# A change to a kernel

A Trainium2 kernel in raw Bass. Each change is traced through the code before it is run; then its result is given, and at the end why.

## The inputs

From the reference program:

~~~python
kernel_name = 'mk_gnn_resnorm_d4_gnn_r32_29bca6'
~~~

The reference program's inputs, by name, type and shape:

~~~text
x: float32 [3125, 128]
src: int32 [100000]
dst: int32 [100000]
edge_attr_32: float32 [100000, 32]
edge_attr_64: float32 [100000, 64]
edge_weight: float32 [100000]
L0_gnn_msg_w1: float32 [320, 128]
L0_gnn_msg_b1: float32 [128]
L0_gnn_ln1_g: float32 [128]
L0_gnn_ln1_b: float32 [128]
L0_gnn_msg_w2: float32 [128, 128]
L0_gnn_msg_b2: float32 [128]
L0_gnn_upd_w1: float32 [256, 128]
L0_gnn_upd_b1: float32 [128]
L0_gnn_ln2_g: float32 [128]
L0_gnn_ln2_b: float32 [128]
L0_gnn_upd_w2: float32 [128, 128]
L0_gnn_upd_b2: float32 [128]
L1_gnn_beta: float32 [1]
L1_gnn_eps: float32 [1]
L2_gnn_W1: float32 [160, 256]
L2_gnn_b1: float32 [256]
L2_gnn_g1: float32 [256]
L2_gnn_be1: float32 [256]
L2_gnn_W2: float32 [256, 128]
L2_gnn_b2: float32 [128]
L2_gnn_Wu: float32 [256, 128]
L2_gnn_bu: float32 [128]
L2_gnn_gu: float32 [128]
L2_gnn_beu: float32 [128]
L3_gnn_W: float32 [128, 256]
L3_gnn_b: float32 [128]
~~~

## The kernel

This version passes the check below. Parts that the changes do not touch are left out, as marked.

~~~python
import concourse.bass as bass
from concourse import mybir
from contextlib import ExitStack
P = 128
N = 3125
NBLK = 25
NPAD = NBLK * P
DUMMY = NPAD - 1
E = 100000
NCH = 784
EP = NCH * P
CB = 4
NBAT = NCH // CB
NG = NBAT // 2
GE = 2 * CB * P
# ... lines 16 to 23 stand in the diff
EPS = 1e-5
F32 = mybir.dt.float32
BF16 = mybir.dt.bfloat16
I32 = mybir.dt.int32
ALU = mybir.AluOpType
ACT = mybir.ActivationFunctionType
AX = mybir.AxisListType.X
class Queues:
    def __init__(self, nc, ctx, prefix="s_"):
        self.nc, self.ctx = nc, ctx
        self.q = {n: [] for n in ("pe", "dve", "act", "pool", "sp")}
        self.seen = {n: {} for n in self.q}
# ... lines 36 to 43 left out
    def wait(self, eng, after):
        for tok in after:
            if tok is None:
                continue
            if isinstance(tok, list):
                self.wait(eng, tok)
                continue
            name, v = tok
            if self.seen[eng].get(name, 0) < v:
                self.seen[eng][name] = v
                s = self.sems[name]
                self.q[eng].append(lambda e, s=s, v=v: e.wait_ge(s, v))
    def op(self, eng, fn, *after):
        self.wait(eng, after)
        name = self.own[eng]
        self.count[name] += 1
        s = self.sems[name]
        self.q[eng].append(lambda e: fn(e).then_inc(s, 1))
        return (name, self.count[name])
    def dma(self, eng, name, fn, *after):
        self.wait(eng, after)
        self.count[name] += 16
        s = self.sems[name]
        self.q[eng].append(lambda e: fn(e).then_inc(s, 16))
        return (name, self.count[name])
    def dma_either(self, eng, name, cond, yes, no, *after):
        self.wait(eng, after)
# ... lines 71 to 79 left out
    def branch(self, other, cond):
        for eng, q in self.q.items():
            def go(e, eng=eng, sub=list(other.q[eng])):
                with e.If(cond(eng)):
                    for f in sub:
                        f(e)
            q.append(go)
    def barrier(self):
        toks = [(n, c) for n, c in self.count.items() if c]
        for eng in self.q:
            self.wait(eng, toks)
class Arena:
    def __init__(self, t, words):
        self.t, self.words, self.at = t, words, 0
    def reset(self):
        self.at = 0
    def get(self, *shape, dt=F32):
        n = 1
        for s in shape:
            n *= s
        w = n if dt != BF16 else (n + 1) // 2
        w = (w + 7) // 8 * 8
        assert self.at + w <= self.words, (self.at, w)
        v = self.t[:, self.at:self.at + w]
        self.at += w
        if dt != F32:
            v = v.bitcast(dt)
        v = v[:, 0:n]
        if len(shape) == 2:
            v = v.rearrange("p (a b) -> p a b", b=shape[1])
        if len(shape) == 3:
            v = v.rearrange("p (a b c) -> p a b c", b=shape[1], c=shape[2])
        return v
def build(nc, A, out):
    with ExitStack() as ctx:
        Q = Queues(nc, ctx)
        op, dma = Q.op, Q.dma
        def sb(name, shape, dt=F32):
            return ctx.enter_context(nc.sbuf_tensor(name, [P] + shape, dt))
        def dram(name, shape, dt=F32):
            return nc.dram_tensor(name, shape, dt).ap()
        AW = 40400
        arena = Arena(sb("arena", [AW]), AW)
        PS = ctx.enter_context(nc.psum_tensor("PS", [P, 4096], F32))
        def bank(i, n=512):
            return PS[:, 512 * i:512 * i + n]
        ident = sb("ident", [P])
        ltri = sb("ltri", [P])
        iotaf = sb("iotaf", [P])
        pcol = sb("pcol", [1])
        nodeid = sb("nodeid", [NBLK])
        onesF = sb("onesF", [P])
        xn = sb("xn", [NBLK, P])
        srcF = sb("srcF", [NCH])
        srcI = sb("srcI", [NCH], I32)
        dstF = sb("dstF", [NCH])
        loF = sb("loF", [NCH])
        hiF = sb("hiF", [NCH])
        idxG = sb("idxG", [NCH], I32)
        wcol = sb("wcol", [NG])
        d0I = sb("d0I", [NG], I32)
        flag = sb("flag", [2], I32)
        eF = sb("eF", [NCH])
        beta = sb("beta", [1])
        epsc = sb("epsc", [1])
        endI = sb("endI", [NBLK], I32)
        deg = sb("deg", [NBLK])
        has = sb("has", [NBLK])
        Mx = sb("Mx", [NBLK])
        Sx = sb("Sx", [NBLK])
        small = sb("small", [16, NBLK])
        W1ab = sb("W1ab", [2 * P])
        We = sb("We", [2 * P])
        cols = sb("cols", [8])
        wA = sb("wA", [2 * P])
        wB = sb("wB", [2 * P])
# ... lines 156 to 161 stand in the diff
        sF = dram("sF", (EP,))
# ... lines 163 to 169 stand in the diff
        Rs = dram("Rs", (EP, 99))
        eTs = dram("eTs", (96, EP))
        srt = dram("srt", (3, EP + 1))
        S32 = dram("S32", (P, EP), BF16)
        T0 = dram("T0", (NPAD, 2 * P))
        T1 = dram("T1", (NPAD, XW))
        T2 = dram("T2", (NPAD, 2 * P))
        T3 = dram("T3", (NPAD, P))
        tabs = [dram(f"tab{k}", (TR, XW)) for k in range(KT)]
        H0 = dram("H0", (EP, P))
        H1 = dram("H1", (EP, P))
        H2 = dram("H2", (EP, 2 * P))
        H3 = dram("H3", (EP, P))
        s_ld = Q.sem("s_ld")
        s_st = Q.sem("s_st")
        s_init = Q.sem("s_init")
        s_g = Q.sem("s_g")
        def row(v, n):
            return v.rearrange("(a n) -> a n", a=1).to_broadcast([P, n])
        state = {"last": None}
        def step(eng, fn):
            state["last"] = op(eng, fn, state["last"])
            return state["last"]
        def load(fns, eng="sp", sem=s_ld):
            for fn in fns:
                tok = dma(eng, sem, fn, state["last"])
            state["last"] = [state["last"], tok]
            return tok
        op("pool", lambda e: e.memset(ident[:, :], 0.0))
        op("pool", lambda e: e.memset(ltri[:, :], 1.0))
        op("pool", lambda e: e.memset(onesF[:, :], 1.0))
        op("pool", lambda e: e.iota(iotaf[:, :], [[1, P]], base=0, channel_multiplier=0,
                                    allow_small_or_imprecise_dtypes=True))
        op("pool", lambda e: e.iota(pcol[:, :], [[0, 1]], base=NPAD, channel_multiplier=1,
                                    allow_small_or_imprecise_dtypes=True))
        a = op("pool", lambda e: e.iota(nodeid[:, :], [[P, NBLK]], base=0, channel_multiplier=1,
# ... lines 206 to 208 left out
        a = op("pool", lambda e: e.affine_select(out=ltri[:, :], in_=ltri[:, :], compare_op=ALU.is_gt, fill=0.0,
                                                 base=0, pattern=[[-1, P]], channel_multiplier=1), a)
        state["last"] = a
# ... lines 212 to 217 left out
        PN = PS[:, 0:NPAD].rearrange("p (b f) -> p b f", f=P)
        def center(w, n, parts, c):
# ... lines 220 to 222 left out
            step("dve", lambda e: e.tensor_scalar(w, w, small[0:parts, 7, c:c + 1], None, ALU.subtract))
# ... lines 224 to 230 left out
        def product(pairs):
            def go(e):
                for b in range(NBLK):
                    for i, (t, w) in enumerate(pairs):
# ... lines 235 to 237 left out
        def table(xT, w, width, T, big, bias=None):
            for b0 in range(0, NBLK, 13):
                nb_ = min(13, NBLK - b0)
                def go(e, b0=b0, nb_=nb_):
                    for b in range(nb_):
                        ins = e.matmul(PS[:, b * width:(b + 1) * width], xT[:, b0 + b, :], w, start=True, stop=True)
                    return ins
                step("pe", go)
                if bias is None:
                    step("act", lambda e, b0=b0, nb_=nb_: e.activation(
                        flat(big)[:, b0 * width:(b0 + nb_) * width], PS[:, 0:nb_ * width], ACT.Copy))
                else:
                    step("dve", lambda e, b0=b0, nb_=nb_: e.tensor_tensor(
                        big[:, b0:b0 + nb_, :], PS[:, 0:nb_ * width].rearrange("p (b f) -> p b f", f=width),
                        bc(bias, nb_), ALU.add))
            load([lambda e: e.dma_start(T.rearrange("(b p) d -> p b d", p=P), big)])
# ... lines 254 to 270 left out
        def rstd_of(v, rs, n):
            step("dve", lambda e: e.tensor_scalar(v, v, 1.0 / n, EPS, ALU.mult, ALU.add))
            state["last"] = rsqrt(v, rs, small[:, 14, :], small[:, 15, :], state["last"])
# ... lines 274 to 280 left out
        def ln_plain(y, sq):
            step("dve", lambda e: e.tensor_reduce(small[:, 8, :], y, AX, ALU.add))
            step("dve", lambda e: e.tensor_scalar(small[:, 8, :], small[:, 8, :], 1.0 / P, None, ALU.mult))
            step("dve", lambda e: e.tensor_tensor(y, y, bf(small[:, 8, :]), ALU.subtract))
# ... lines 285 to 288 left out
        def gather_ends(H, w, dst):
            load([lambda e, b=b: e.indirect_dma_start(
                out=dst[:, b, :], out_offset=None, in_=H,
                in_offset=bass.IndirectOffsetOnAxis(ap=endI[:, b:b + 1], axis=0)) for b in range(NBLK)],
                "pool", s_g)
        ring_sems = {}
        def ring(name, n):
            if name not in ring_sems:
                ring_sems[name] = [Q.sem(f"{name}{i}") for i in range(n)]
            return ring_sems[name]
        def gather(sems, b, T, idx, dst, *after):
            s = sems[b % len(sems)]
            for c in range(CB):
                tok = dma("pool", s, lambda e, c=c: e.indirect_dma_start(
                    out=dst[:, c, :], out_offset=None, in_=T,
                    in_offset=bass.IndirectOffsetOnAxis(ap=idx[:, CB * b + c:CB * b + c + 1], axis=0)), *after)
            return tok
        def pipeline(stages):
            last = max(lag for lag, _ in stages)
            for i in range(NBAT + last):
# ... lines 309 to 316 left out
        o_sem, tab_sem = ring("so", 3), ring("tb", KT)
# ... lines 318 to 323 left out
        def grow(v, g):
            return row(v[g * GE:(g + 1) * GE], GE)
# ... lines 326 to 334 left out
        def backend2(b, nh, psB, s, Ob, H):
# ... lines 336 to 344 left out
            put("so", b, dma("sp", o_sem[b % 3], lambda e: e.dma_start(
                H[b * CB * P:(b + 1) * CB * P, :].rearrange("(c p) f -> p c f", p=P), Ob[b % 3]), g0("O", b)))
        def rows_load(b, rowsR, R, n=4):
            if b % 2 == 0:
                g = b // 2
                put("kR", g, dma("sp", k_sem[g % n], lambda e: e.dma_start(rowsR[g % n], grow(R, g)),
# ... lines 351 to 354 left out
        def sort_by_destination(dI, dFt, sFt, wI, dPf):
            L = Queues(nc, ctx, "f_")
            s_l, s_k, s_r = L.sem("f_l"), L.sem("f_k"), L.sem("f_r")
            for eng in Q.q:
                Q.wait(eng, [state["last"]])
                Q.q[eng].append(lambda e, eng=eng: unsorted.update(
                    {eng: e.value_load(flag[0:1, 1:2], min_val=0, max_val=EP)}))
# ... lines 362 to 377 left out
            l = L.dma("sp", s_l, lambda e: e.dma_start(keyR.rearrange("(p j) -> p j", j=NCH), keyI), l)
            col = keyI.bitcast(F32)
            loop_sem = L.sem("f_loop")
            for w in range(8):
                k = L.dma("sp", s_k, lambda e, w=w: e.dma_start(
                    keys.bitcast(I32), row(keyR[w * KW:(w + 1) * KW], KW)), l, z)
                L.wait("dve", [k])
                def count(e, w=w):
                    s = L.sems[loop_sem]
                    with e.Fori(0, NCH) as j:
                        e.tensor_scalar(jk, keys, col[:, bass.ds(j, 1)], 0.0, ALU.is_lt, ALU.add,
                                        accum_out=rk[:, bass.ds(j, 1)]).then_inc(s, 1)
# ... lines 390 to 393 left out
                L.wait("dve", [z])
# ... lines 395 to 400 left out
            L.barrier()
# ... lines 402 to 404 left out
            with nc.allow_non_contiguous_dma(reason="edge features beside each other"):
                for q in range(NCH // J):
                    j0, r = q * J, R[q % 2]
                    a = L.dma("sp", rl[q % 2][0], lambda e, r=r, j0=j0: e.dma_start(
                        r[:, :, 0:64], A["ea64"].rearrange("(p j) f -> p j f", j=NCH)[:, j0:j0 + J, :]), done.get(q - 2))
                    b = L.dma("sp", rl[q % 2][1], lambda e, r=r, j0=j0: e.dma_start(
                        r[:, :, 64:96], A["ea32"].rearrange("(p j) f -> p j f", j=NCH)[:, j0:j0 + J, :]), done.get(q - 2))
                    def lists(e, r=r, j0=j0):
                        e.tensor_copy(r[:, :, 96], dFt[:, j0:j0 + J])
                        e.tensor_copy(r[:, :, 97], sFt[:, j0:j0 + J])
                        return e.tensor_copy(r[:, :, 98], wI[:, j0:j0 + J])
                    c = L.op("dve", lists, done.get(q - 2))
                    for j in range(J):
                        done[q] = L.dma("pool", rs[q % 2], lambda e, r=r, j=j, j0=j0: e.indirect_dma_start(
                            out=Rs, out_offset=bass.IndirectOffsetOnAxis(ap=rankI[:, j0 + j:j0 + j + 1], axis=0),
                            in_=r[:, j, :], in_offset=None), a, b, c)
            L.barrier()
            ws = [L.sem(f"f_w{i}") for i in range(2)]
            done, ld = {}, {}
            L.dma("sp", s_l, lambda e: e.dma_start(srt[0:1, 0:1], neg1[0:1, :]))
            for q in range(NCH // J):
                r, o = R[q % 2], O[q % 2]
                a = L.dma("sp", rl[q % 2][0], lambda e, r=r, q=q: e.dma_start(
                    r, Rs[q * J * P:(q + 1) * J * P, :].rearrange("(j p) f -> p j f", p=P)), ld.get(q - 2))
                def tr(e, r=r):
                    for j in range(J):
                        ins = e.transpose(PS[0:FW, j * P:(j + 1) * P], r[:, j, :], ident[:, :])
                    return ins
                ld[q] = t = L.op("pe", tr, a, done.get(q - 1))
                c = L.op("dve", lambda e, o=o: e.tensor_copy(o[0:FW, :], PS[0:FW, 0:J * P]), t, done.get(q - 2))
                L.dma("sp", ws[q % 2], lambda e, o=o, q=q: e.dma_start(
                    eTs[:, q * J * P:(q + 1) * J * P], o[0:96, :]), c)
                done[q] = L.dma("sp", ws[q % 2], lambda e, o=o, q=q: e.dma_start(
                    srt[:, 1 + q * J * P:1 + (q + 1) * J * P], o[96:99, :]), c)
            L.barrier()
            for i, (t, o) in enumerate(((dFt, 1), (sFt, 1), (wI, 1), (dPf, 0))):
                L.dma("sp", s_r, lambda e, i=i, t=t, o=o: e.dma_start(
                    t, srt[i % 3, o:o + EP].rearrange("(p j) -> p j", j=NCH)))
            L.barrier()
            Q.branch(L, lambda eng: unsorted[eng] > 0)
        def edge_features(n0, n, t, c0):
            src = A["ea64T"] if n == 64 else A["ea32T"]
            return (lambda: unsorted["sp"] > 0,
# ... lines 448 to 453 stand in the diff
            sI = arena.get(NCH, dt=I32)
            wI = arena.get(NCH)
            dFt = arena.get(NCH)
            sFt = arena.get(NCH)
            kt = arena.get(NCH)
            kb = arena.get(NCH, dt=BF16)
            nb = arena.get(NCH, dt=BF16)
            load([
                lambda e: e.dma_start(dI, A["dst"][1:EP + 1].rearrange("(p j) -> p j", j=NCH)),
                lambda e: e.dma_start(dP, A["dst"][0:EP].rearrange("(p j) -> p j", j=NCH)),
# ... lines 464 to 469 stand in the diff
            def floats(e):
                e.tensor_copy(dFt, dI)
                e.tensor_copy(sFt, sI)
                return e.tensor_copy(dPf, dP)
            step("dve", floats)
            step("dve", lambda e: e.tensor_tensor(kt, dPf, dFt, ALU.is_gt))
            step("dve", lambda e: e.tensor_reduce(small[:, 0, 0:1], kt, AX, ALU.add))
            step("pe", lambda e: e.matmul(PS[:, 0:1], onesF[:, :], small[:, 0, 0:1], start=True, stop=True))
            step("dve", lambda e: e.tensor_copy(flag[:, 1:2], PS[:, 0:1]))
# ... lines 479 to 518 stand in the diff
                        o = 1024 * i + 112 * t + (64 if t >= 4 else 0)
                        ins = e.transpose(PS[:, o:o + 112], rows[0:112, i, t, :], ident[0:112, 0:112])
                return ins
            step("pe", tr_lists)
# ... lines 523 to 576 stand in the diff
            step("dve", windows)
            step("dve", lambda e: e.tensor_scalar(out_w, rel, float(P), None, ALU.is_ge))
            fl = out_w.rearrange("p g c -> p (g c)")
            def outside(e):
                e.tensor_reduce(small[:, 13, 0:1], fl, AX, ALU.add)
                return e.scalar_tensor_tensor(out=rel.rearrange("p g c -> p (g c)"), in0=dstF[:, :],
                                              scalar=-float(DUMMY), in1=fl, op0=ALU.add, op1=ALU.mult)
# ... lines 584 to 616 stand in the diff
            NR = 7
            Gs = [arena.get(CB, 2 * P) for _ in range(NR)]
            eT = [arena.get(GE) for _ in range(3)]
            sR = [arena.get(GE) for _ in range(3)]
            wR = [arena.get(GE) for _ in range(3)]
            dR = [arena.get(GE) for _ in range(3)]
            kR = [arena.get(GE, dt=BF16) for _ in range(4)]
            Tw = [arena.get(2 * P) for _ in range(4)]
            OT = [arena.get(CB * P) for _ in range(2)]
            r1 = [arena.get(CB * P) for _ in range(2)]
            r2 = [arena.get(CB, P) for _ in range(2)]
            s1 = [arena.get(CB * P) for _ in range(2)]
# ... lines 629 to 634 left out
            X2 = [arena.get(CB, XW) for _ in range(3)]
# ... lines 636 to 645 left out
            sg = [arena.get(C2) for _ in range(4)]
            OL = arena.get(C2, P)
            OH = arena.get(C2, NBLK)
            fst = arena.get(C2)
            RH = arena.get(C2, 2, NBLK)
            DM = [arena.get(C2 + 1, NBLK) for _ in range(2)]
            DS = [arena.get(C2 + 1, NBLK) for _ in range(2)]
            DX = arena.get(C2 + 1, NBLK)
            op("dve", lambda e: e.memset(DM[0][:, C2, :], -BIG))
            op("dve", lambda e: e.memset(DS[0][:, C2, :], 0.0))
            for x2 in X2:
                op("dve", lambda e, x2=x2: e.memset(x2[:, :, P:XW], 0.0))
# ... lines 658 to 663 stand in the diff
            psC = PS[:, 0:1024]
            def L0_rows(b):
                if b % 2 == 0:
                    g = b // 2
                    put("eT", g, Q.dma_either("sp", e_sem[g % 3], *edge_features(0, 64, eT[g % 3][0:64, :], g * GE),
                                              g0("C", b - 5)))
                    put("sR", g, dma("sp", s_sem[g % 3], lambda e: e.dma_start(sR[g % 3], grow(sF, g)), g0("S1", b - 5)))
                    put("wR", g, dma("sp", w_sem[g % 3], lambda e: e.dma_start(wR[g % 3], grow(wF, g)), g0("S", b - 5)))
                    put("dR", g, dma("sp", d_sem[g % 3], lambda e: e.dma_start(dR[g % 3], grow(dF, g)), g0("OT", b - 5)))
                    put("kR", g, dma("sp", k_sem[g % 4], lambda e: e.dma_start(kR[g % 4], grow(keepR, g)),
                                     g0("scan", b - 7)))
                    def window(e):
                        v = e.value_load(d0I[0:1, g:g + 1], min_val=0, max_val=NPAD - 1)
                        return e.dma_start(Tw[g % 4], T0b[bass.ds(v, P), :])
                    put("Tw", g, dma("sp", t_sem[g % 4], window, g0("C", b - 7)))
            def L0_gather(b):
                put("gs", b, gather(gs_sem[0:NR], b, T0, srcI, Gs[b % NR], g0("T", b - NR)))
            def L0_outside(b):
                seen = dict(Q.seen["pool"])
                got = g0("gs", b)
                x = gx_sem[0]
                def go(e):
                    with e.If(out_of_window["v"] > 0):
                        e.wait_ge(Q.sems[got[0]], got[1])
                        for c in range(CB):
                            e.indirect_dma_start(
                                out=Gs[b % NR][:, c, :], out_offset=None, in_=T0b[:, :],
                                in_offset=bass.IndirectOffsetOnAxis(ap=idxG[:, CB * b + c:CB * b + c + 1], axis=0),
                                compute_op=ALU.add).then_inc(Q.sems[x], 16)
                        e.wait_ge(Q.sems[x], 16 * CB * (b + 1))
                Q.q["pool"].append(go)
                assert seen == Q.seen["pool"]
# ... lines 696 to 701 left out
            def L0_C(b):
                g, h0 = b // 2, b % 2 * CB * P
                def C(e):
                    for c in range(CB):
                        e.matmul(psC[:, c * 2 * P:(c + 1) * 2 * P], eT[g % 3][0:65, h0 + c * P:h0 + (c + 1) * P],
                                 We[0:65, :], start=True, stop=False)
# ... lines 708 to 721 left out
            def L0_V(b):
                def V(e):
                    for c in range(CB):
                        ins = e.activation(Vm[b % 2][:, c, :], Sm[b % 6][:, c, :], ACT.Copy, bias=-MASK, scale=MASK,
                                           accum_out=cn[b % 8][:, c:c + 1])
                    return ins
                put("V", b, op("act", V, g0("S1", b), g0("ex", b - 2), g0("X", b - 8)))
            def L0_S2(b):
# ... lines 730 to 743 left out
                for k in range(max(len(steps), len(mine))):
                    if k < len(steps):
                        tok = op("dve", steps[k], tok or rs_after(b - 1))
                    if k < len(mine):
                        last = op("dve", mine[k], *after)
                put("S", b, last)
# ... lines 750 to 753 left out
                def S3(e):
                    e.tensor_scalar(mm[b % 4], mg[g % 4][:, o:o + CB], -1.0, None, ALU.mult)
                    return e.scalar_tensor_tensor(out=mF[b % 2], in0=cb[g % 4][:, o:o + CB], scalar=float(EP),
                                                  in1=srcF[:, sl], op0=ALU.mult, op1=ALU.add)
                put("S3", b, op("dve", S3, g0("S", b), g0("ex", b - 4), g0("S4", b - 2)))
            def L0_S4(b):
                put("S4", b, op("dve", lambda e: e.tensor_scalar(iA[b % 10], mF[b % 2], pcol[:, 0:1], None, ALU.min),
                                g0("S3", b), g0("sc", b - 10)))
            def L0_sq(b):
                g, o, t = b // 2, b % 2 * CB, Gs[b % NR]
                def sq(e):
                    for c in range(CB):
                        for hh in range(2):
                            i = 2 * (o + c) + hh
                            ins = e.activation(ja[:, 2 * c + hh, :], t[:, c, hh * P:(hh + 1) * P], ACT.Square,
                                               accum_out=var[g % 3][:, i:i + 1])
                    return ins
                put("sq", b, op("act", sq, g0("t", b), g0("rs", 2 * g - 5), g0("sq", b - 1)))
            def L0_ex(b):
                g, o = b // 2, b % 2 * CB
                def ex(e):
                    for c in range(CB):
                        ins = e.activation(Vm[b % 2][:, c, :], Vm[b % 2][:, c, :], ACT.Exp,
                                           bias=mm[b % 4][:, c:c + 1], accum_out=sg[g % 4][:, o + c:o + c + 1])
# ... lines 778 to 794 left out
            def L0_A(b):
# ... lines 796 to 799 left out
                def onehot(e):
                    e.tensor_tensor(OL, bc(iotaf[:, :], C2), bf(loF[:, sl]), ALU.is_equal)
                    e.tensor_tensor(OH, bc(iotaf[:, 0:NBLK], C2), bf(hiF[:, sl], NBLK), ALU.is_equal)
# ... lines 803 to 819 left out
            def L0_dm(b):
# ... lines 821 to 830 left out
                put("df", b, op("dve", lambda e: e.tensor_tensor(DX, dm, bc(dmn[:, C2, :], C2 + 1), ALU.subtract),
# ... lines 832 to 859 left out
            def L0_r(b):
                def r(e):
                    e.activation(r1[b % 2], bank(2), ACT.Relu, bias=cols[:, 1:2], scale=cols[:, 0:1])
                    return e.activation(flat(r2[b % 2]), bank(3), ACT.Relu, bias=cols[:, 1:2], scale=cols[:, 0:1])
# ... lines 864 to 878 left out
            def L0_OR(b):
# ... lines 880 to 883 left out
                put("so", b, dma("sp", o_sem[b % 2], lambda e: e.dma_start(
# ... lines 885 to 892 left out
            def L0_X(b):
                def X(e):
                    e.activation(X2[b % 3][:, :, P], cn[b % 8], ACT.Copy, bias=float(P), scale=1.0 / MASK)
                    return e.activation(X2[b % 3][:, :, 0:P], bank(6).rearrange("p (c f) -> p c f", f=P), ACT.Copy)
                put("X", b, op("act", X, g0("SS", b), g0("sc", b - 3)))
            def L0_scatter(b):
                toks = []
                for c in range(CB):
                    k = CB * b + c
                    prev = tk.get(("tab", k - KT))
                    tok = dma("pool", tab_sem[k % KT], lambda e, c=c, k=k: e.indirect_dma_start(
                        out=tabs[k % KT], out_offset=bass.IndirectOffsetOnAxis(ap=iA[b % 10][:, c:c + 1], axis=0),
                        in_=X2[b % 3][:, c, :], in_offset=None, compute_op=ALU.add), g0("X", b), g0("S4", b), prev)
# ... lines 906 to 912 left out
            last = g0("red", NBAT - 1)
            op("dve", lambda e: e.tensor_copy(Mx[:, :], DM[NG % 2][:, C2, :]), last)
            op("dve", lambda e: e.tensor_copy(Sx[:, :], DS[NG % 2][:, C2, :]), last)
        def L0_nodes():
            Q.barrier()
# ... lines 918 to 924 left out
            xT = arena.get(NBLK, P)
# ... lines 926 to 963 left out
        def L1_table():
            Q.barrier()
# ... lines 966 to 982 left out
        def L1_edges():
            Q.barrier()
# ... lines 985 to 997 left out
            def cut_load(b):
                if b % 2 == 0:
                    g = b // 2
                    sl = slice(256 * g, 256 * g + 256)
                    put("eq", g, Q.dma_either("sp", e_sem[g % 2], lambda: unsorted["sp"] > 0,
# ... lines 1003 to 1010 left out
            def cut_r(b):
                if b % 2 == 0:
                    g = b // 2
                    put("r1", g, op("dve", lambda e: e.tensor_tensor(er[g % 2], eq[g % 2], e3[g % 2][:, 0, :],
                                                                     ALU.subtract), g0("c1", g), g0("c3", g - 2)))
# ... lines 1016 to 1020 left out
            def cut_3(b):
                if b % 2 == 0:
                    g = b // 2
                    put("c3", g, op("dve", lambda e: e.tensor_tensor(e3[g % 2][:, 2, :], er[g % 2], e3[g % 2][:, 1, :],
                                                                     ALU.subtract), g0("c2", g)))
            def cut_store(b):
                if b % 2 == 0:
                    g = b // 2
                    sl = slice(256 * g, 256 * g + 256)
                    dma("sp", q_sem[g % 2], lambda e: e.dma_start(cut[:, 0:3, sl], e3[g % 2]), g0("c3", g))
                    put("sS", g, dma("sp", q_sem[g % 2], lambda e: e.dma_start(cut[:, 3, sl], e3[g % 2][:, 0, :]),
                                     g0("c3", g)))
            def L1_load(b):
                put("gs", b, gather(gsem[0:6], b, T1, srcI, G[b % 6], g0("T", b - 6)))
            def L1_front(b):
                put("pm", b, op("dve", lambda e: e.tensor_tensor(pm[b % 4], eF[:, CB * b:CB * b + CB],
                                                                 G[b % 6][:, :, P], ALU.subtract),
# ... lines 1038 to 1046 left out
            pipeline([(0, lambda b: rows_load(b, kR, keepR, 6)), (0, cut_load),
# ... lines 1048 to 1051 left out
        def L1_nodes_L2_table():
            Q.barrier()
            arena.reset()
            state["last"] = None
# ... lines 1056 to 1059 left out
            xT = arena.get(NBLK, P)
            big = arena.get(NBLK, 2 * P)
            gather_ends(H1, P, F)
            step("dve", lambda e: e.tensor_tensor(F, F, bf(has[:, :]), ALU.mult))
# ... lines 1064 to 1067 left out
            W1 = A["L2_gnn_W1"]
            load([lambda e: e.dma_start(W1ab[:, :], W1[0:P, :]),
                  lambda e: e.dma_start(wD[:, :], row(A["L2_gnn_b1"], 2 * P))] +
                 [lambda e, k=k: e.dma_start(wC[32 * k:32 * k + 32, :], W1[P:P + 32, :]) for k in range(4)] +
                 [lambda e, i=i, n=n: e.dma_start(cols[:, 2 * i:2 * i + 2], A[n].rearrange("(h n) -> n h", n=P),
                                                  allow_slow_non_contiguous=True)
                  for i, n in enumerate(("L2_gnn_g1", "L2_gnn_be1"))])
            center(W1ab[:, :], 2 * P, P, 0)
# ... lines 1076 to 1079 left out
            step("dve", lambda e: e.tensor_tensor(wC[:, :], wC[:, :], cut[0], ALU.subtract))
            step("dve", lambda e: e.tensor_copy(cut[1], wC[:, :]))
            step("dve", lambda e: e.tensor_tensor(cut[2], wC[:, :], cut[1], ALU.subtract))
# ... lines 1083 to 1089 left out
            transposed(xn, xT)
            table(xT, W1ab[:, :], 2 * P, T2, big, wD[:, :])
        def L2_edges():
            Q.barrier()
            arena.reset()
# ... lines 1095 to 1106 left out
            def L2_rows(b):
                rows_load(b, kR, keepR, 6)
                if b % 2 == 0:
                    g = b // 2
                    put("eT", g, dma("sp", e_sem[g % 3], lambda e: e.dma_start(eT[g % 3], S32[:, g * GE:(g + 1) * GE]),
                                     g0("C", b - 5)))
            def L2_load(b):
                put("gs", b, gather(gsem, b, T2, srcI, G[b % 10], g0("T", b - 10)))
            psC = PS[:, 0:1024]
# ... lines 1116 to 1127 left out
            def L2_sq(b):
                q, o, t = b // 4, b % 4 * CB, G[b % 10]
                def sq(e):
                    for c in range(CB):
                        ins = e.activation(ja[:, c, :], t[:, c, :], ACT.Square, accum_out=var[q % 3][:, o + c:o + c + 1])
# ... lines 1133 to 1155 left out
            def L2_r(b):
                def r(e):
                    for h in range(2):
                        ins = e.activation(hT[b % 2][:, h, :], bank(2 + h), ACT.Gelu, bias=cols[:, 2 + h:3 + h],
                                           scale=cols[:, h:h + 1])
# ... lines 1161 to 1165 left out
            def L2_back(b):
                backend2(b, 2, PS[:, 2048:3072], s2, Ob, H2)
            pipeline([(0, L2_rows), (3, L2_t), (9, L2_T), (2, L2_front), (9, L2_r), (11, L2_back), (3, L2_sq), (10, L2_scan),
                      (4, L2_rstd), (8, L2_D), (0, L2_load)])
        def L2_nodes_L3_table():
            Q.barrier()
            arena.reset()
            state["last"] = None
# ... lines 1174 to 1177 left out
            xT = arena.get(NBLK, P)
            aT = arena.get(NBLK, P)
            bT = arena.get(NBLK, P)
            load([lambda e: e.dma_start(wA[:, 0:P], A["L2_gnn_W2"][0:P, :]),
                  lambda e: e.dma_start(wA[:, P:2 * P], A["L2_gnn_W2"][P:2 * P, :]),
                  lambda e: e.dma_start(wB[:, 0:P], A["L2_gnn_Wu"][0:P, :]),
                  lambda e: e.dma_start(wB[:, P:2 * P], A["L2_gnn_Wu"][P:2 * P, :]),
                  lambda e: e.dma_start(wC[:, 0:P], A["WaT"][:, :]),
                  lambda e: e.dma_start(wD[:, 0:P], A["WbT"][:, :])] +
                 [lambda e, i=i, n=n: e.dma_start(v_[:, i, 0:P], row(A[n], P)) for i, n in enumerate(
# ... lines 1188 to 1191 left out
            step("dve", lambda e: e.tensor_tensor(wC[:, 0:P], wC[:, 0:P], wD[:, 0:P], ALU.subtract))
            gather_ends(H2, 2 * P, F)
            step("dve", lambda e: e.tensor_tensor(F, F, bf(has[:, :], 2 * P), ALU.mult))
# ... lines 1195 to 1197 left out
            step("dve", lambda e: e.tensor_tensor(Y, bc(v_[:, 0, 0:P]), bf(deg[:, :]), ALU.mult))
            step("dve", lambda e: e.tensor_tensor(Y, Y, PN, ALU.add))
            transposed(Y, aT)
            transposed(xn, xT)
            product([(xT, wB[:, 0:P]), (aT, wB[:, P:2 * P])])
# ... lines 1203 to 1208 left out
            transposed(xn, xT)
            product([(xT, wD[:, 0:P])])
            step("act", lambda e: e.activation(Y, PN, ACT.Copy))
            load([lambda e: e.dma_start(T3.rearrange("(b p) d -> p b d", p=P), Y)])
        def L3_edges():
            Q.barrier()
            arena.reset()
# ... lines 1216 to 1220 left out
            def L3_load(b):
                put("gs", b, gather(gsem[0:6], b, T3, srcI, G[b % 6], g0("T", b - 6)))
# ... lines 1223 to 1228 left out
            pipeline([(0, lambda b: rows_load(b, kR, negR, 6)),
# ... lines 1230 to 1232 left out
        def L3_nodes():
            Q.barrier()
            arena.reset()
            state["last"] = None
# ... lines 1237 to 1239 left out
            Z = arena.get(NBLK, P)
            xT = arena.get(NBLK, P)
            gather_ends(H3, P, F)
            transposed(xn, xT)
            product([(xT, wC[:, 0:P])])
            step("dve", lambda e: e.tensor_tensor(Y, PN, bc(v_[:, 4, 0:P]), ALU.add))
            step("dve", lambda e: e.tensor_tensor(Y, Y, F, ALU.add))
            step("dve", lambda e: e.tensor_tensor(Y, Y, bf(has[:, :]), ALU.mult))
            step("dve", lambda e: e.tensor_tensor(Y, Y, xn[:, :, :], ALU.add))
            ln_plain(Y, Z)
            nf = N // P
            load([lambda e: e.dma_start(out[0:nf * P, :].rearrange("(b p) d -> p b d", p=P), xn[:, 0:nf, :]),
# ... lines 1252 to 1258 stand in the diff
        L1_edges()
        L1_nodes_L2_table()
        L2_edges()
        L2_nodes_L3_table()
        L3_edges()
        L3_nodes()
        block = ctx.enter_context(nc.Block())
        @block.sync
        def _(e):
            for f in Q.q["sp"]:
                f(e)
        @block.tensor
        def _(e):
            for f in Q.q["pe"]:
                f(e)
        @block.vector
        def _(e):
            for f in Q.q["dve"]:
                f(e)
        @block.scalar
        def _(e):
            for f in Q.q["act"]:
                f(e)
        @block.gpsimd
        def _(e):
            for f in Q.q["pool"]:
                f(e)
def kernel(**inputs):
# ... lines 1287 to 1292 left out
    x = padded(a.pop("x"), NPAD, 0)
# ... lines 1294 to 1304 left out
    feed, A = {}, {}
    for name, v in arrays.items():
        feed[f"in_{name}"] = np.ascontiguousarray(v)
        A[name] = nc.dram_tensor(f"in_{name}", v.shape, mybir.dt.from_np(v.dtype), kind="ExternalInput").ap()
    out = nc.dram_tensor("out_x", (N, P), F32, kind="ExternalOutput").ap()
    build(nc, A, out)
    r = run_bass_kernel_spmd(nc, [feed], core_ids=[0])
    return r.results[0]["out_x"]
~~~

## The check

Each version is built for the chip and then run in the instruction-level simulator with its race detector on. The run must end, and the outputs must be finite and agree with the reference within bounds. A version can fail by a data race, a semaphore race, a deadlock, NaN or inf, wrong values, a read of memory that it has not written, or a refusal by the build. The simulator fills memory that was never written with NaN and refuses most reads of bytes that still belong to an earlier tile. The race detector takes semaphore waits and drains, with what follows from them, as order. Queue order serves between TensorE's matmuls and transposes, except in the row-tile case below; on another engine it does not order a compute instruction's write after an earlier compute instruction's read, whatever the distance. It also counts as data races, when nothing orders them, two engines on one PSUM bank and 32-partition quadrant, reads included; two matmuls from different row tiles of one tiling mode into one bank and quadrant; and two Pool instructions in which different Q7 cores both read or both write the same 16 partitions, the cores being counted from each operand's start partition. A wait on an engine's compute instruction covers its earlier compute instructions. Most reads of SBUF or PSUM bytes last written under another tensor's name are refused, padding included.

## Change 1, to the kernel above

~~~diff
--- before.py
+++ after.py
@@ -16,8 +16,6 @@
 TR = NPAD + P
 KT = 4
 XW = 132
-SUB = 28
-NSAMP = NCH * P // SUB
 BIG = 3.0e38
 MASK = 2.0 ** 120
 MAGIC = float(0x5f3759df)
@@ -156,6 +154,7 @@
         wC = sb("wC", [2 * P])
         wD = sb("wD", [2 * P])
         vec = sb("vec", [5, P])
+        onep = sb("onep", [1])
         wX = sb("wX", [2 * P], BF16)
         wY = sb("wY", [2 * P], BF16)
         dF = dram("dF", (EP,))
@@ -163,7 +162,6 @@
         wF = dram("wF", (EP,))
         keepR = dram("keepR", (EP,), BF16)
         negR = dram("negR", (EP,), BF16)
-        sampR = dram("sampR", (NSAMP,))
         ubR = dram("ubR", (NPAD + 1,))
         T0b = dram("T0b", (TR, 2 * P))
         keyR = dram("keyR", (EP,), I32)
@@ -448,6 +446,7 @@
                     lambda e: e.dma_start(t, eTs[n0:n0 + n, c0:c0 + GE]),
                     lambda e: e.dma_start(t, src[:, c0:c0 + GE]))
         def edge_lists():
+            w1 = A["L0_gnn_msg_w1"]
             dI = arena.get(NCH, dt=I32)
             dP = arena.get(NCH, dt=I32)
             dPf = arena.get(NCH)
@@ -464,6 +463,12 @@
                 lambda e: e.dma_start(sI, A["src"].rearrange("(p j) -> p j", j=NCH)),
                 lambda e: e.dma_start(wI, A["edge_weight"].rearrange("(p j) -> p j", j=NCH)),
                 lambda e: e.dma_start(xn[:, :, :], A["x"].rearrange("(b p) d -> p b d", p=P)),
+                lambda e: e.dma_start(W1ab[:, 0:P], w1[0:P, :]),
+                lambda e: e.dma_start(W1ab[:, P:2 * P], w1[P:2 * P, :]),
+                lambda e: e.dma_start(We[0:64, 0:P], w1[2 * P:2 * P + 64, :]),
+                lambda e: e.dma_start(We[64:65, 0:P], A["L0_gnn_msg_b1"].rearrange("(a n) -> a n", a=1)),
+                lambda e: e.dma_start(cols[:, 0:1], A["L0_gnn_ln1_g"].rearrange("(n a) -> n a", a=1)),
+                lambda e: e.dma_start(cols[:, 1:2], A["L0_gnn_ln1_b"].rearrange("(n a) -> n a", a=1)),
                 lambda e: e.dma_start(beta[:, :], row(A["L1_gnn_beta"], 1)),
                 lambda e: e.dma_start(epsc[:, :], row(A["L1_gnn_eps"], 1)),
             ])
@@ -479,40 +484,34 @@
             mark = arena.at
             sort_by_destination(dI, dFt, sFt, wI, dPf)
             arena.at = mark
-            samp = arena.get(SUB)
             rows = arena.get(3, 7, P)
-            sampB = arena.get(NSAMP)
-            junk = arena.get(NSAMP)
-            zero = arena.get(3 * TR)
-            sub = arena.get(NBLK, SUB)
-            onep = arena.get(1)
+            sampB = arena.get(NCH)
+            junk = arena.get(NCH)
+            zero = arena.get(TR // P * XW)
+            sub = arena.get(NBLK, P)
+            op("pool", lambda e: e.memset(zero, 0.0), state["last"])
+            zeroed = op("pool", lambda e: e.memset(onep[:, :], 0.0))
             def conv(e):
                 e.tensor_tensor(kt, dFt, dPf, ALU.is_equal)
-                e.memset(zero, 0.0)
-                e.memset(onep, 0.0)
-                e.memset(samp, 0.0)
                 return e.tensor_scalar(wI, wI, beta[:, 0:1], None, ALU.mult)
             step("dve", conv)
             def conv2(e):
                 e.tensor_copy(kb, kt)
-                e.tensor_copy(samp, dFt.rearrange("p (a b) -> p a b", b=SUB)[:, :, 0])
                 return e.tensor_scalar(nb, kt, -1.0, BIG, ALU.add, ALU.mult)
             step("dve", conv2)
-            for k in range(KT):
-                dma("sp", s_init, lambda e, k=k: e.dma_start(
-                    tabs[k].rearrange("(p r) c -> p (r c)", p=P), zero[:, 0:TR // P * XW]), state["last"])
             load([
                 lambda e: e.dma_start(dF.rearrange("(p j) -> p j", j=NCH), dFt),
                 lambda e: e.dma_start(sF.rearrange("(p j) -> p j", j=NCH), sFt),
                 lambda e: e.dma_start(wF.rearrange("(p j) -> p j", j=NCH), wI),
-                lambda e: e.dma_start(keepR.rearrange("(p j) -> p j", j=NCH), kb),
-                lambda e: e.dma_start(negR.rearrange("(p j) -> p j", j=NCH), nb),
-                lambda e: e.dma_start(sampR.rearrange("(p j) -> p j", j=SUB), samp),
             ])
-            dma("sp", s_init, lambda e: e.dma_start(T0b[NPAD:TR, :], zero[:, 0:2 * P]), state["last"])
             load([lambda e, i=i, t=t: e.dma_start(rows[0:112, i, :, :], t.rearrange("(t q p) -> q t p", q=112, p=P))
-                  for i, t in enumerate((sF, dF, wF))] +
-                 [lambda e: e.dma_start(sampB, row(sampR, NSAMP))])
+                  for i, t in enumerate((sF, dF, wF))])
+            dma("sp", s_init, lambda e: e.dma_start(keepR.rearrange("(p j) -> p j", j=NCH), kb))
+            dma("sp", s_init, lambda e: e.dma_start(negR.rearrange("(p j) -> p j", j=NCH), nb))
+            dma("sp", s_init, lambda e: e.dma_start(T0b[NPAD:TR, :], zero[:, 0:2 * P]), zeroed)
+            for k in range(KT):
+                dma("sp", s_init, lambda e, k=k: e.dma_start(
+                    tabs[k].rearrange("(p r) c -> p (r c)", p=P), zero), zeroed)
             def tr_lists(e):
                 for i in range(3):
                     for t in range(7):
@@ -523,54 +522,49 @@
             def ev_lists(e):
                 for i, d in enumerate((srcF, dstF, eF)):
                     e.tensor_copy(d[:, 0:448], PS[:, 1024 * i:1024 * i + 448])
-                    e.tensor_copy(d[:, 448:784], PS[:, 1024 * i + 512:1024 * i + 848])
+                    ins = e.tensor_copy(d[:, 448:784], PS[:, 1024 * i + 512:1024 * i + 848])
                     if i == 0:
                         e.tensor_copy(srcI[:, 0:448], PS[:, 0:448])
-                        ins = e.tensor_copy(srcI[:, 448:784], PS[:, 512:848])
+                        e.tensor_copy(srcI[:, 448:784], PS[:, 512:848])
                 return ins
             step("dve", ev_lists)
-            for b in range(NBLK):
-                step("dve", lambda e, b=b: e.tensor_scalar(junk, sampB, nodeid[:, b:b + 1], 0.0, ALU.is_le, ALU.add,
-                                                           accum_out=small[:, 0, b:b + 1]))
+            def first_dst(e):
+                e.matmul(PS[:, 3072:3584], onesF[0:1, :], dstF[0:1, 0:512], start=True, stop=True)
+                return e.matmul(PS[:, 3584:3856], onesF[0:1, :], dstF[0:1, 512:784], start=True, stop=True)
+            step("pe", first_dst)
+            step("dve", lambda e: e.tensor_copy(sampB, PS[:, 3072:3856]))
+            lists = state["last"]
+            L0_tables()
+            state["last"] = lists
+            def whole(e):
+                for b in range(NBLK):
+                    ins = e.tensor_scalar(junk, sampB, nodeid[:, b:b + 1], 0.0, ALU.is_le, ALU.add,
+                                          accum_out=small[:, 0, b:b + 1])
+                return ins
+            step("dve", whole)
             kI = small[:, 1, :].bitcast(I32)
             step("dve", lambda e: e.tensor_scalar(small[:, 2, :], small[:, 0, :], -1.0, 0.0, ALU.add, ALU.max))
             step("dve", lambda e: e.tensor_copy(kI, small[:, 2, :]))
-            dF28 = dF.rearrange("(s i) -> s i", i=SUB)
-            load([lambda e, b=b: e.indirect_dma_start(
-                out=sub[:, b, :], out_offset=None, in_=dF28,
-                in_offset=bass.IndirectOffsetOnAxis(ap=kI[:, b:b + 1], axis=0)) for b in range(NBLK)],
-                "pool", s_g)
-            def cnt28(e):
-                for b in range(NBLK):
-                    ins = e.tensor_scalar(junk[:, SUB * b:SUB * b + SUB], sub[:, b, :], nodeid[:, b:b + 1], 0.0, ALU.is_le, ALU.add,
-                                          accum_out=small[:, 3, b:b + 1])
-                return ins
-            step("dve", cnt28)
-            step("dve", lambda e: e.scalar_tensor_tensor(out=small[:, 4, :], in0=small[:, 2, :], scalar=float(SUB),
-                                                         in1=small[:, 3, :], op0=ALU.mult, op1=ALU.add))
-            step("dve", lambda e: e.tensor_scalar(endI[:, :], small[:, 4, :], -1.0, 0.0, ALU.add, ALU.max))
-            with nc.allow_non_contiguous_dma(reason="3200 counts, once"):
-                load([lambda e: e.dma_start(ubR[0:1].rearrange("(a b) -> a b", a=1), onep[0:1, 0:1]),
-                      lambda e: e.dma_start(ubR[1:NPAD + 1].rearrange("(b p) -> p b", p=P), small[:, 4, :],
-                                            allow_slow_non_contiguous=True)])
-                load([lambda e: e.dma_start(small[:, 5, :], ubR[0:NPAD].rearrange("(b p) -> p b", p=P),
-                                            allow_slow_non_contiguous=True)])
-            step("dve", lambda e: e.tensor_tensor(deg[:, :], small[:, 4, :], small[:, 5, :], ALU.subtract))
-            step("dve", lambda e: e.tensor_scalar(has[:, :], deg[:, :], 0.5, None, ALU.is_gt))
+            dFc = dF.rearrange("(s i) -> s i", i=P)
+            state["last"], lists = dma("pool", s_g, lambda e: e.indirect_dma_start(
+                out=sub[:, 0, :], out_offset=None, in_=dFc,
+                in_offset=bass.IndirectOffsetOnAxis(ap=kI[:, 0:1], axis=0)), state["last"]), state["last"]
+            for b in range(1, NBLK):
+                state["last"] = dma("pool", s_g, lambda e, b=b: e.indirect_dma_start(
+                    out=sub[:, b, :], out_offset=None, in_=dFc,
+                    in_offset=bass.IndirectOffsetOnAxis(ap=kI[:, b:b + 1], axis=0)))
+            gathered, state["last"] = state["last"], lists
             loI, hiI = arena.get(NCH, dt=I32), arena.get(NCH, dt=I32)
             d0B, rel, out_w = arena.get(NG), arena.get(NG, 8), arena.get(NG, 8)
             def digits(e):
                 e.tensor_scalar(loI, srcI[:, :], 127, None, ALU.bitwise_and)
+                e.tensor_copy(d0B, sampB.rearrange("p (g c) -> p g c", c=8)[:, :, 0])
+                e.tensor_scalar(small[:, 12, 0:1], pcol[:, :], -float(NPAD), None, ALU.add)
                 return e.tensor_scalar(hiI, srcI[:, :], 7, None, ALU.logical_shift_right)
             step("dve", digits)
-            def digits2(e):
+            def windows(e):
                 e.tensor_copy(loF[:, :], loI)
-                return e.tensor_copy(hiF[:, :], hiI)
-            step("dve", digits2)
-            step("pe", lambda e: e.matmul(PS[:, 0:NG], onesF[0:1, :], dstF[0:1, 0:NCH:8], start=True, stop=True))
-            step("dve", lambda e: e.tensor_copy(d0B, PS[:, 0:NG]))
-            step("dve", lambda e: e.tensor_scalar(small[:, 12, 0:1], pcol[:, :], -float(NPAD), None, ALU.add))
-            def windows(e):
+                e.tensor_copy(hiF[:, :], hiI)
                 e.tensor_scalar(wcol[:, :], d0B, small[:, 12, 0:1], None, ALU.add)
                 e.tensor_copy(d0I[:, :], d0B)
                 return e.tensor_tensor(rel, dstF[:, :].rearrange("p (g c) -> p g c", c=8), bf(d0B, 8), ALU.subtract)
@@ -584,33 +578,39 @@
             step("dve", outside)
             step("dve", lambda e: e.tensor_scalar(idxG[:, :], rel.rearrange("p g c -> p (g c)"), float(DUMMY), None,
                                                   ALU.add))
-            step("pe", lambda e: e.matmul(PS[:, 0:1], onesF[:, :], small[:, 13, 0:1], start=True, stop=True))
-            step("dve", lambda e: e.tensor_copy(flag[:, 0:1], PS[:, 0:1]))
+            step("pe", lambda e: e.matmul(PS[:, 4000:4001], onesF[:, :], small[:, 13, 0:1], start=True, stop=True))
+            step("dve", lambda e: e.tensor_copy(flag[:, 0:1], PS[:, 4000:4001]))
+            Q.wait("dve", [gathered])
+            def within(e):
+                for b in range(NBLK):
+                    ins = e.tensor_scalar(junk[:, 0:P], sub[:, b, :], nodeid[:, b:b + 1], 0.0, ALU.is_le, ALU.add,
+                                          accum_out=small[:, 3, b:b + 1])
+                return ins
+            step("dve", within)
+            step("dve", lambda e: e.scalar_tensor_tensor(out=small[:, 4, :], in0=small[:, 2, :], scalar=float(P),
+                                                         in1=small[:, 3, :], op0=ALU.mult, op1=ALU.add))
+            step("dve", lambda e: e.tensor_scalar(endI[:, :], small[:, 4, :], -1.0, 0.0, ALU.add, ALU.max))
+        def degrees():
+            with nc.allow_non_contiguous_dma(reason="3200 counts, once"):
+                load([lambda e: e.dma_start(ubR[0:1].rearrange("(a b) -> a b", a=1), onep[0:1, 0:1]),
+                      lambda e: e.dma_start(ubR[1:NPAD + 1].rearrange("(b p) -> p b", p=P), small[:, 4, :],
+                                            allow_slow_non_contiguous=True)])
+                load([lambda e: e.dma_start(small[:, 5, :], ubR[0:NPAD].rearrange("(b p) -> p b", p=P),
+                                            allow_slow_non_contiguous=True)])
+            step("dve", lambda e: e.tensor_tensor(deg[:, :], small[:, 4, :], small[:, 5, :], ALU.subtract))
+            step("dve", lambda e: e.tensor_scalar(has[:, :], deg[:, :], 0.5, None, ALU.is_gt))
         def L0_tables():
-            Q.barrier()
-            arena.reset()
-            state["last"] = None
             xT = arena.get(NBLK, P)
             big = arena.get(NBLK, 2 * P)
-            w1 = A["L0_gnn_msg_w1"]
-            load([lambda e: e.dma_start(W1ab[:, 0:P], w1[0:P, :]),
-                  lambda e: e.dma_start(W1ab[:, P:2 * P], w1[P:2 * P, :]),
-                  lambda e: e.dma_start(We[0:64, 0:P], w1[2 * P:2 * P + 64, :]),
-                  lambda e: e.dma_start(We[64:65, 0:P], A["L0_gnn_msg_b1"].rearrange("(a n) -> a n", a=1)),
-                  lambda e: e.dma_start(cols[:, 0:1], A["L0_gnn_ln1_g"].rearrange("(n a) -> n a", a=1)),
-                  lambda e: e.dma_start(cols[:, 1:2], A["L0_gnn_ln1_b"].rearrange("(n a) -> n a", a=1))])
             center(W1ab[:, 0:P], P, P, 0)
             center(W1ab[:, P:2 * P], P, P, 1)
             center(We[0:65, 0:P], P, 65, 2)
             step("dve", lambda e: e.tensor_copy(We[0:65, P:2 * P], We[0:65, 0:P]))
             transposed(xn, xT)
             table(xT, W1ab[:, :], 2 * P, T0, big)
-            W1ba = arena.get(2 * P)
-            def swap(e):
-                e.tensor_copy(W1ba[:, 0:P], W1ab[:, P:2 * P])
-                return e.tensor_copy(W1ba[:, P:2 * P], W1ab[:, 0:P])
-            step("dve", swap)
-            table(xT, W1ba, 2 * P, T0b[0:NPAD, :], big)
+            swapped = T0b[0:NPAD, :].rearrange("(b p) d -> p b d", p=P)
+            load([lambda e: e.dma_start(swapped[:, :, 0:P], big[:, :, P:2 * P]),
+                  lambda e: e.dma_start(swapped[:, :, P:2 * P], big[:, :, 0:P])])
         def L0_edges():
             Q.barrier()
             arena.reset()
@@ -658,6 +658,8 @@
             for t in eT:
                 op("dve", lambda e, t=t: e.memset(t[64:65, :], 1.0))
             Q.barrier()
+            state["last"] = None
+            degrees()
             out_of_window = {}
             Q.q["pool"].append(lambda e: out_of_window.update(v=e.value_load(flag[0:1, 0:1], min_val=0,
                                                                              max_val=EP)))
@@ -1252,7 +1254,6 @@
                   lambda e: e.dma_start(out[nf * P:N, :], xn[0:N - nf * P, nf, :])])
             Q.barrier()
         edge_lists()
-        L0_tables()
         L0_edges()
         L0_nodes()
         L1_table()
~~~

### Trace

1. The hunks, in order.
 - `SUB`, `NSAMP` and `sampR` go. `onep` becomes an SBUF tensor `[P,1]`.
 - The first load gains `W1ab`, `We` and `cols`.
 - In `edge_lists`, `rows`, `sampB`, `junk`, `zero` and `sub` change size. The zero and `onep` memsets move to Pool. The `s_init` stores move after the `rows` loads.
 - `ev_lists` returns another instruction. `first_dst` writes PSUM columns 3072 to 3855. `L0_tables()` runs inside `edge_lists`.
 - `whole` and `within` do 25 counts each in one `op`. The 25 gathers use `s_g`. `d0B` comes from `sampB`. The flag matmul moves to column 4000.
 - `degrees()` is split off and called in `L0_edges`. `L0_tables` loses its barrier and reset, and `T0b` is stored from `big` with its halves swapped.

2. Arena space. The eight 784-word lists give 6272, and `kb` and `nb` add 784, so the mark is 7056. `rows` is 2688 (9744), `sampB` and `junk` are 784 each (11312), `zero` is 26*132 = 3432 (14744), `sub` is 3200 (17944). `xT` takes 3200 (21144), `big` 6400 (27544), `loI` and `hiI` 1568 (29112), `d0B` 104, `rel` and `out_w` 784 each (30784). The limit is 40400, so it fits. `xT` and `big` overlap nothing that is live.

3. Pool memsets. Is `zero` still in use by the sorting branch? The branch ends in `L.barrier()` for every engine, and the Pool memset is queued after it with `state["last"]`. `zeroed` is the token of the `onep` memset, and a wait on it covers the earlier memset. The stores to `T0b[NPAD:TR]` and `tabs` wait on `zeroed`. A tab is 3328*132 words, or 3432 per partition, equal to `zero`. Closed.

4. `keepR` and `negR` are stored with no `after`. SP already waited for `conv2` in `load([dF, sF, wF])`, because `load` passes `state["last"]`. `kb` and `nb` are ready. They are reused only after the `Q.barrier()` of `L0_edges`.

5. `ev_lists`: for i = 0, 1, 2 the last `ins` is the second copy into `eF`, the final instruction of the function. A wait on it covers `srcI` and `dstF`.

6. `first_dst`: columns 3072:3584 are bank 6 and 3584:3856 are in bank 7, so each matmul stays in one bank. It waits for `ev_lists`. `dstF[0, j]` is `dF[128*j]`, since `rows` puts (t,q) at column 112*t+q. The copy to `sampB` follows by token. `table` later writes 13*256 = 3328 columns, reaching bank 6, after a chain that starts at that copy. Closed.

7. `L0_tables` without a barrier. Its first step waits on `lists`, and `W1ab`, `We` and `cols` were loaded before that. `big` is fully written by the two ACT copies. The `T0` store and the two swapped stores wait for them. Columns 0:128 of `T0b` get the second half and 128:256 the first, as `W1ba` gave. The discarded last token is covered by the barrier in `L0_edges`. The bodies of `center` and `transposed` are partly left out; `center` shows row 7 of `small`.

8. After `state["last"] = lists`, DVE work can overlap the ACT copies of `table`. Do they meet in PSUM? `table` ends at column 3327, bank 6. The later matmul and copy use column 4000, bank 7. The former `PS[:, 0:NG]` matmul is gone. No bank meets.

9. Gathers. The first one waits on the `kI` copy, which follows transitively from the stores of `dF`. The other 24 stand behind that wait on Pool. `dF` viewed as 784 rows of 128 has indices 0 to 783. The last token is the total of all increments on `s_g`, with 400 from this batch, so `Q.wait("dve", [gathered])` means all 25 landed. The count is 128*k plus the matches in the row. With no sample matching, k = 0 and the row count is 0. The end index is right.

10. `whole`, traced trip by trip. b = 0 is `e.tensor_scalar(junk, sampB, nodeid[:, 0:1], ..., accum_out=small[:, 0, 0:1])`. It writes all 784 words of `junk`. b = 1 writes the same 784 words, b = 12 again, b = 24 again. Only `accum_out` moves. `op` puts one `then_inc(s, 1)` on the returned instruction, b = 24, and the wait stands before b = 0. Between b = 0 and b = 1 there is no wait and no drain instruction.

11. Does something else order those writes? The removed version used `step("dve", ...)` for each b, so each count waited for the previous one's token before rewriting `junk`. The removed `cnt28`, which was one `op`, wrote `junk[:, SUB*b:SUB*b+SUB]`, separate bytes each trip. `L0_sq` writes `ja[:, 2*c+hh, :]`, separate slices, and waits on `g0("sq", b - 1)` before writing them again on the same engine. The check takes semaphore waits and drains as order and names queue order as serving only for TensorE. The Trainium skill, on VectorE's DRAIN, says that the pipeline flush is a start-to-start gap and not a data-visibility fence. It speaks of reads after writes and does not settle two writes. Nothing printed orders the 24 adjacent pairs of writes to `junk`.

12. `within` repeats the pattern: `junk[:, 0:P]` is the output for b = 0, 1, ..., 24 in one `op`. Its first write is ordered after `whole` by the steps between. The inner 24 pairs are not.

13. `digits` and `windows`: `d0B`, `small[:, 12, 0:1]`, `loI` and `hiI` are written in `digits` and read in `windows` behind a token. 784 = 98*8 fits `d0B`. Closed.

14. `degrees()`: rows 4 of `small` and `onep` are written before the barrier. The reload of `ubR` waits for both stores through the `s_ld` total, and DVE waits for the reload. `deg` and `has` are complete before `L0_nodes`. No cycle arises.

15. Weighing. Values, space, bounds and semaphore totals hold. The remaining fault is the unordered rewriting of `junk`, met first in `whole` and on every schedule, again in `within`. The doubt is whether the detector counts two writes of one in-order engine to a scratch that nobody reads. The careful slices and waits of the surrounding code, which the change drops exactly here, point to yes. The forecast is a data race on `junk`.

Verdict before the run: it fails with a data race (chance of passing: 30 in 100).

### Result

The version failed with a data race.

~~~text
RaceCondition: Single-core race (core 0)
WRITE(arena) without proper synchronization with prior op WRITE(arena) which is DVE instruction #30, but this WRITE is only synchronized with DVE instructions through #28.
Prior Instruction I-26439 : DVE TensorScalarPtr out=[dt.float32@arena_set+10528:[[40400, 128], [1, 784]], dt.float32@small_set:[[400, 128], [1, 1]]] in=[dt.float32@arena_set+9744:[[40400, 128], [1, 784]], dt.float32@nodeid_set:[[25, 128], [1, 1]], 0] op0=AluOpType.is_le reverse0=False op1=AluOpType.add reverse1=False apply_transpose=False is_tensor_scalar_addr=False is_scalar_tensor_tensor=False is_tensor_tensor_scan=False negate_second_output=False 
Current Instruction I-26440 : DVE TensorScalarPtr out=[dt.float32@arena_set+10528:[[40400, 128], [1, 784]], dt.float32@small_set+1:[[400, 128], [1, 1]]] in=[dt.float32@arena_set+9744:[[40400, 128], [1, 784]], dt.float32@nodeid_set+1:[[25, 128], [1, 1]], 0] op0=AluOpType.is_le reverse0=False op1=AluOpType.add reverse1=False apply_transpose=False is_tensor_scalar_addr=False is_scalar_tensor_tensor=False is_tensor_tensor_scan=False negate_second_output=False 
~~~

## Trying a fix

Steps 10 to 12 found it: I-26439 and I-26440 are `whole` at b = 0 and 1, both writing the 784 words of `junk` at 10528, with DVE order known only through #28. Each rewrite, in `within` too, needs a wait; `step` per count supplies it.

~~~diff
--- before.py
+++ after.py
@@ -537,10 +537,7 @@
             L0_tables()
             state["last"] = lists
-            def whole(e):
-                for b in range(NBLK):
-                    ins = e.tensor_scalar(junk, sampB, nodeid[:, b:b + 1], 0.0, ALU.is_le, ALU.add,
-                                          accum_out=small[:, 0, b:b + 1])
-                return ins
-            step("dve", whole)
+            for b in range(NBLK):
+                step("dve", lambda e, b=b: e.tensor_scalar(junk, sampB, nodeid[:, b:b + 1], 0.0, ALU.is_le, ALU.add,
+                                                           accum_out=small[:, 0, b:b + 1]))
             kI = small[:, 1, :].bitcast(I32)
             step("dve", lambda e: e.tensor_scalar(small[:, 2, :], small[:, 0, :], -1.0, 0.0, ALU.add, ALU.max))
@@ -582,10 +579,7 @@
             step("dve", lambda e: e.tensor_copy(flag[:, 0:1], PS[:, 4000:4001]))
             Q.wait("dve", [gathered])
-            def within(e):
-                for b in range(NBLK):
-                    ins = e.tensor_scalar(junk[:, 0:P], sub[:, b, :], nodeid[:, b:b + 1], 0.0, ALU.is_le, ALU.add,
-                                          accum_out=small[:, 3, b:b + 1])
-                return ins
-            step("dve", within)
+            for b in range(NBLK):
+                step("dve", lambda e, b=b: e.tensor_scalar(junk[:, 0:P], sub[:, b, :], nodeid[:, b:b + 1], 0.0,
+                                                           ALU.is_le, ALU.add, accum_out=small[:, 3, b:b + 1]))
             step("dve", lambda e: e.scalar_tensor_tensor(out=small[:, 4, :], in0=small[:, 2, :], scalar=float(P),
                                                          in1=small[:, 3, :], op0=ALU.mult, op1=ALU.add))
~~~

Each count now waits for the token of the count before it, so every rewrite of `junk` is ordered in both loops. Arena space and the wait on `gathered` stay as they were; the DVE semaphore gains 48 increments, all counted by `op`. The remaining risk is a second fault behind the first, in the overlap of `L0_tables` with the counts, where `center` and `transposed` are partly left out. That risk looks small. Chance of passing: 83 in 100.

The patched version passed the check.

The run confirms that waits between the counts close the race; the patched version was not run on a chip. The patch cures the fault and gives up part of the change, the 25 counts in one `op`, in both loops. For `within`, distinct output bytes per trip, as in `cnt28`, should let one `op` stand, but 25 trips of 128 words take 3200 words and `junk` has 784, so `junk` is too small for that. No run tested either hunk alone, and the failing run stopped before `within`.

## Why change 1 failed

The check decides the case: it takes semaphore waits and drains as order, and VectorE's queue order does not serve for two writes of the same bytes, even to scratch that nobody reads.

Before the change, each count over `sampB` had its own `step`, which waited for the previous token. `cnt28` was one `op` but wrote separate slices.

On a chip the results would likely be unharmed (not run). Nothing reads what the counts write to `junk`, the accumulator columns are distinct, and the Trainium skill calls the VectorE queue strict FIFO.

The trace in hindsight. The forecast before the failing run was right. Step 10 decided it by tracing `junk` through its trips against a single wait and a single increment, and step 11 contrasted this with the removed code. The arena sums of step 2 place `sampB` and `junk` where the message has them. Step 1 is wrong in one detail: it lists `rows` among the tensors that change size, but the line `rows = arena.get(3, 7, P)` is unchanged. Step 2 uses the right size, so nothing later rests on the slip. Step 15's doubt, whether two writes of an unread scratch on one engine count, is settled: they do. Step 12's second fault in `within` was not reached in the failing run; the patched version orders those writes too. Step 7 rested partly on the left-out bodies of `center` and `transposed`, as it said, and the patched version passed with that overlap in place.

To carry over. When separately waited instructions of an engine other than TensorE are folded into one `op` with one increment, check every output of the loop, unread scratch outputs included, for bytes that two trips both write. Give each trip its own bytes, or put a wait or a drain between the trips.
